# A change to a kernel

A Trainium2 kernel in raw Bass. Each change is traced through the code before it is run; then its result is given, and at the end why.

## The inputs

From the reference program:

~~~python
kernel_name = 'mk_seq_postln_d2_jaxref_r8_f2ff0c'
~~~

The reference program's inputs, by name, type and shape:

~~~text
L0_attn_x: float32 [2, 1024, 128]
L0_attn_Wq: float32 [128, 128]
L0_attn_bq: float32 [128]
L0_attn_Wk: float32 [128, 128]
L0_attn_bk: float32 [128]
L0_attn_Wv: float32 [128, 128]
L0_attn_bv: float32 [128]
L0_attn_Wo: float32 [128, 128]
L0_attn_bo: float32 [128]
L0_ffn_Wr: float32 [128, 8]
L0_ffn_br: float32 [8]
L0_ffn_W1: float32 [8, 128, 256]
L0_ffn_b1: float32 [8, 256]
L0_ffn_W2: float32 [8, 256, 128]
L0_ffn_b2: float32 [8, 128]
L1_attn_q_a: float32 [16, 128, 64]
L1_attn_q_b: float32 [16, 64, 8]
L1_attn_k_a: float32 [16, 128, 64]
L1_attn_k_b: float32 [16, 64, 8]
L1_attn_v_w: float32 [128, 128]
L1_attn_v_b: float32 [128]
L1_attn_o_w: float32 [128, 128]
L1_attn_o_b: float32 [128]
L1_ffn_q_w: float32 [128, 128]
L1_ffn_q_b: float32 [128]
L1_ffn_k_w: float32 [128, 64]
L1_ffn_k_b: float32 [64]
L1_ffn_v_w: float32 [128, 64]
L1_ffn_v_b: float32 [64]
L1_ffn_o_w: float32 [128, 128]
L1_ffn_o_b: float32 [128]
L1_ffn_router_w: float32 [128, 8]
L1_ffn_router_b: float32 [8]
L1_ffn_w1: float32 [8, 128, 256]
L1_ffn_b1: float32 [8, 256]
L1_ffn_w2: float32 [8, 256, 128]
L1_ffn_b2: float32 [8, 128]
~~~

## The kernel

This version passes the check below. Parts that the changes do not touch are left out, as marked.

~~~python
from contextlib import ExitStack
import concourse.bass as bass
from concourse import mybir
ALU = mybir.AluOpType
ACT = mybir.ActivationFunctionType
AX = mybir.AxisListType
F32 = mybir.dt.float32
BF16 = mybir.dt.bfloat16
U32 = mybir.dt.uint32
I32 = mybir.dt.int32
P = 128
B, S, D = 2, 1024, 128
T = B * S
NT = T // P
TB = S // P
H = 16
NH = B * H
E = 8
F = 2 * D
FB = F // P
CH = 512
NCH = T // CH
TPC = CH // P
PARTS = 3
RING = 4
AHEAD = 2
Q = 32
LOWEST = -3.0e38
LN_EPS = 1e-5
RANK = 64
MIX = 0.3
class Attention:
    def __init__(self, layer, head_dim, scale_dim, causal):
        self.layer = layer
        self.hd = head_dim
        self.width = H * head_dim
# ... lines 37 to 63 left out
        self.chunks = len(self.by_key)
# ... lines 65 to 71 left out
    def query_diagonal(self, c):
        return self.causal and c < 2
ATTENTIONS = [Attention(0, 8, 8, True), Attention(1, 8, 8, True), Attention(2, 4, 4, False)]
def build(nc, inp, out):
    ctx = ExitStack()
    with ctx:
        def sb(name, shape, dt=F32):
            return ctx.enter_context(nc.sbuf_tensor(name, shape, dt))
        sems = {}
        def sem(name):
            if name not in sems:
                sems[name] = ctx.enter_context(nc.semaphore(name))
            return sems[name]
        qk_dram = [[nc.dram_tensor(f"{w}_parts_{a.layer}", (PARTS, B, a.width, S), BF16, kind="Internal").ap()
# ... lines 86 to 88 left out
        x_plus = sb("x_plus", [P, NT, D])
        acc = sb("acc", [P, NT, D])
# ... lines 91 to 109 left out
        heads_out = sb("heads_out", [P, NH * TB * 8])
        a_tok = sb("a_tok", [P, NT, D])
# ... lines 112 to 114 left out
        mean_var = sb("mean_var", [P, NT, 2])
        std = sb("std", [P, NT])
        rstd = sb("rstd", [P, NT])
# ... lines 118 to 135 left out
        bank = [ctx.enter_context(nc.psum_tensor(f"bank{i}", [P, CH], F32)) for i in range(8)]
        S1 = [bank[0], bank[1], bank[6]]
        S2 = [bank[2], bank[3], bank[5]]
        SUM = bank[4]
        OUT = bank[7]
        neg_ps = bank[7][0:PARTS * TB, 0:P // 2].bitcast(BF16)
        def kx_of(a):
            return kx if a.hd == 8 else kx4
        def v_of(a):
            return v_all[0 if a.hd == 8 else 1]
# ... lines 146 to 149 left out
        def loaded(eng, g):
            eng.wait_ge(sem(f"loaded_{g}"), 16 * len(groups[g]))
        def ge(eng, name, value):
            if isinstance(value, int) and value <= 0:
                return
            eng.wait_ge(sem(name), value)
        def qkv_weights(a):
            if a.layer == 0:
                return w_sb["wqT0"][:], w_sb["wkT0"][:], w_sb["wvT0"][:], w_sb["bv0"], w_sb["bq0"], w_sb["bk0"]
            if a.layer == 1:
                return w_eff[0][:], w_eff[1][:], w_sb["wvT1"][:], w_sb["bv1"], None, None
            return w_sb["wq2"][:], w_sb["wk2"][:], w_sb["wv2"][:], w_sb["bv2"], w_sb["bq2"], w_sb["bk2"]
        block = ctx.enter_context(nc.Block())
        def over_heads(eng, head):
            for slot in range(RING):
                head(0, slot)
            with eng.Fori(1, NH // RING - 1) as turn:
                for slot in range(RING):
                    head(turn, slot)
            for slot in range(RING):
                head(NH // RING - 1, slot)
        def turns_before(layer):
            return layer * (NH // RING)
        def is_first(n):
            return isinstance(n, int) and n == 0
        def is_last(turn, slot, ahead):
            return isinstance(turn, int) and RING * turn + slot + ahead >= NH
        @block.sync
        def _(sp):
            for c in range(NCH):
                sp.dma_start(x[:, TPC * c:TPC * (c + 1), :],
                             inp["x"][0].rearrange("(t p) d -> p t d", p=P)[:, TPC * c:TPC * (c + 1), :]
                             ).then_inc(sem("loaded_x"), 16)
            for g in groups:
                for n in groups[g]:
                    sp.dma_start(w_sb[n][:], inp[n][0]).then_inc(sem(f"loaded_{g}"), 16)
            def attention(a):
                L = a.layer
                C = a.chunks
                def store_parts(b):
                    for w in range(2):
                        sp.wait_ge(sem(f"part3_{L}"), (2 * b + w + 1) * (NCH // B))
                        for p in range(PARTS):
                            sp.dma_start(qk_dram[L][w][p, b], parts[w][0:a.width, p, S * b:S * (b + 1)]
                                         ).then_inc(sem(f"parts_out{b}_{L}"), 16)
                    sp.wait_ge(sem(f"parts_out{b}_{L}"), 16 * 2 * PARTS)
                def by_head(w):
                    return qk_dram[L][w].rearrange("c b (h d) t -> c (b h) d t", d=a.hd)
                def load_head(turn, slot):
                    n = RING * turn + slot
                    rows = PARTS * a.hd
                    for i in range(PARTS):
                        q = by_head(0)[i:i + 1, bass.ds(n, 1)].rearrange("c n d t -> (c n) d t").to_broadcast([PARTS, a.hd, S])
                        sp.dma_start(qx[rows * i:rows * (i + 1), slot, :], q).then_inc(sem(f"qk_in{slot}"), 16)
                        k = by_head(1)[:, bass.ds(n, 1)].rearrange("c n d t -> (c n) d t")
                        sp.dma_start(kx_of(a)[rows * i:rows * (i + 1), slot, :], k).then_inc(sem(f"qk_in{slot}"), 16)
                def load_max(turn, slot):
                    for p in range(PARTS):
                        sp.dma_start(qx[a.rows + p:a.rows + p + 1, slot, :],
                                     neg_rows[TB * p:TB * (p + 1), slot, :]).then_inc(sem(f"max_in{slot}"), 16)
                if L == 0:
                    sp.wait_ge(sem("constants"), CONSTANTS)
                store_parts(0)
                for n in range(AHEAD + 1):
                    load_head(0, n)
                store_parts(1)
                ge(sp, f"neg_rows_{L}", 1)
                load_max(0, 0)
                def head(turn, slot):
                    n = RING * turn + slot
                    if not is_last(turn, slot, 3):
                        ge(sp, f"scores_k_{L}", C * n)
                        load_head(turn + (slot + 3) // RING, (slot + 3) % RING)
                    if not is_last(turn, slot, 1):
                        ge(sp, f"neg_rows_{L}", n + 2)
                        load_max(turn + (slot + 1) // RING, (slot + 1) % RING)
                over_heads(sp, head)
            for a in ATTENTIONS:
                attention(a)
            for c in range(NCH):
                sp.wait_ge(sem("normed_4"), c + 1)
                sp.dma_start(out.rearrange("(t p) d -> p t d", p=P)[:, TPC * c:TPC * (c + 1), :],
                             x[:, TPC * c:TPC * (c + 1), :]).then_inc(sem("stored"), 16)
            sp.wait_ge(sem("stored"), 16 * NCH)
        @block.gpsimd
        def _(pool):
            made = [0]
            def constant(ins):
                made[0] += 1
                ins.then_inc(sem("constants"), 1)
            constant(nc.gpsimd.memset(ident[:], 0.0))
            constant(nc.gpsimd.memset(ident16[:], 0.0))
            constant(nc.gpsimd.memset(mask16[:], 0.0))
            pool.wait_ge(sem("constants"), made[0])
            for m in (ident, ident16):
                constant(nc.gpsimd.affine_select(out=m[:], in_=m[:], compare_op=ALU.not_equal, fill=1.0, base=0,
# ... lines 246 to 254 left out
            constant(nc.gpsimd.iota(iota_i[:], pattern=[[1, E]], base=0, channel_multiplier=0))
            pool.wait_ge(sem("constants"), made[0])
            constant(nc.gpsimd.tensor_copy(iota[:], iota_i[:]))
            assert made[0] == CONSTANTS
            def add_bias(L):
                loaded(pool, f"attn{L}")
                if L == 0:
                    pool.wait_ge(sem("loaded_x"), 16 * NCH)
                else:
                    pool.wait_ge(sem(f"normed_{2 * L}"), NCH)
                for c in range(NCH):
                    t = slice(TPC * c, TPC * (c + 1))
                    nc.gpsimd.tensor_tensor(x_plus[:, t, :], x[:, t, :],
                                            w_sb[f"bo{L}"][:].unsqueeze(1).to_broadcast([P, TPC, D]), ALU.add
                                            ).then_inc(sem(f"x_plus_{L}"), 1)
            def attention(a):
                L = a.layer
                C = a.chunks
                def apart(name, value):
                    if not isinstance(value, int):
                        value = pool.to_reg(value)
                        pool.wait_ge(sem("constants"), CONSTANTS)
                    ge(pool, name, value)
                def take_v(turn, slot):
                    n = RING * turn + slot
                    ge(pool, f"pv_{L}", C * (n - 3))
                    nc.gpsimd.tensor_copy(v_head[:, slot, :, 0:a.dv],
                                          v_of(a)[:, bass.ds(n, 1), :, :].rearrange("p n t d -> p (n t) d")
                                          ).then_inc(sem(f"v_head_{L}"), 1)
                def split_max(turn, slot):
                    n = RING * turn + slot
                    whole_m, rest_m = neg_max[:, slot, :], neg_rest[:, slot % 2, :]
                    ge(pool, f"neg_ps_{L}", n - 3)
                    apart(f"neg_max_{L}", n + 1)
                    nc.gpsimd.tensor_copy(neg_parts[:, slot, 0, :], whole_m).then_inc(sem(f"neg_parts_{L}"), 1)
                    pool.wait_ge(sem(f"neg_parts_{L}"), 4 * n + 1)
                    nc.gpsimd.tensor_tensor(rest_m, whole_m, neg_parts[:, slot, 0, :], ALU.subtract
                                            ).then_inc(sem(f"neg_parts_{L}"), 1)
                    apart(f"neg_parts_{L}", 4 * n + 2)
                    nc.gpsimd.tensor_copy(neg_parts[:, slot, 1, :], rest_m).then_inc(sem(f"neg_parts_{L}"), 1)
                    pool.wait_ge(sem(f"neg_parts_{L}"), 4 * n + 3)
                    nc.gpsimd.tensor_tensor(neg_parts[:, slot, 2, :], rest_m, neg_parts[:, slot, 1, :], ALU.subtract
                                            ).then_inc(sem(f"neg_parts_{L}"), 1)
                pool.wait_ge(sem(f"v_all_{L}"), NCH)
                for n in range(AHEAD):
                    take_v(0, n)
                for n in range(AHEAD):
                    split_max(0, n)
                def add_quarters(n, parity):
                    q = by_quarter[:, parity, :, :, 0:a.dv]
                    pool.wait_ge(sem(f"by_quarter_{L}"), n + 1)
                    if not a.causal:
                        ge(pool, f"normalised_{L}", 2 * (n - 1))
                        nc.gpsimd.tensor_tensor(
                            total[:, parity, :, 0:a.dv].rearrange("p (half t) d -> p t half d", half=2),
                            q[:, :, 0:4:2, :], q[:, :, 1:4:2, :], ALU.add).then_inc(sem(f"total_{L}"), 1)
                        return
                    ge(pool, f"total_{L}", a.adds * n)
                    nc.gpsimd.tensor_tensor(pairs[:], q[:, :, 0, :], q[:, :, 1, :], ALU.add
                                            ).then_inc(sem(f"total_{L}"), 1)
                    pool.wait_ge(sem(f"total_{L}"), a.adds * n + 1)
                    ge(pool, f"normalised_{L}", 2 * (n - 1))
                    nc.gpsimd.tensor_tensor(total[:, parity, 4:8, :], pairs[:], q[:, :, 2, :], ALU.add
                                            ).then_inc(sem(f"total_{L}"), 1)
                    nc.gpsimd.tensor_copy(total[:, parity, 0:4, :], q[:, :, 3, :]).then_inc(sem(f"total_{L}"), 1)
                def mask(turn, slot, which):
                    n = RING * turn + slot
                    c = a.masked[which]
                    p = probs[:, (C * slot + c) % a.probs_ring, :].rearrange("p (t q) -> p t q", q=P)
                    apart(f"probs_{L}", C * n + c + 1)
                    nc.gpsimd.affine_select(out=p, in_=p, compare_op=ALU.is_ge, fill=0.0, base=0,
                                            pattern=[[0, 4], [1, P]], channel_multiplier=-1
                                            ).then_inc(sem(f"masked_{L}"), 1)
# ... lines 328 to 333 left out
                    if not is_first(RING * turn + slot):
                        add_quarters(RING * turn + slot - 1, (slot + 1) % 2)
                    if a.causal:
                        mask(turn, slot, 1)
                    if not is_last(turn, slot, AHEAD):
                        split_max(*ahead)
                over_heads(pool, head)
                add_quarters(NH - 1, (NH - 1) % 2)
            def gather_heads(a):
                pool.wait_ge(sem(f"normalised_{a.layer}"), 2 * NH)
                src = heads_out[:, 0:NH * TB * a.hd].rearrange("p (b h t d) -> p b h t d", b=B, h=H, t=TB)
                for t in range(NT):
                    nc.gpsimd.tensor_copy(a_tok[:, t, 0:a.width].rearrange("p (h d) -> p h d", h=H),
                                          src[:, t // TB, :, t % TB, :]).then_inc(sem(f"a_tok_{a.layer}"), 1)
            for a in ATTENTIONS:
                if a.layer < 2:
                    add_bias(a.layer)
                attention(a)
                gather_heads(a)
        @block.scalar
        def _(act):
            def transposed(k):
                for c in range(NCH):
                    act.wait_ge(sem(f"xT_ps_{k}"), c + 1)
                    nc.scalar.activation(xT[:, CH * c:CH * (c + 1)], bank[c % 2][:], ACT.Copy
                                         ).then_inc(sem(f"xT_{k}"), 1)
            def effective_weights():
                for w in range(2):
                    act.wait_ge(sem("w_eff_ps"), w + 1)
                    nc.scalar.activation(w_eff[w][:], bank[6 + w][:, 0:D], ACT.Copy).then_inc(sem("w_eff"), 1)
            def qkv(a):
                L = a.layer
                wd = a.width
                *_, bq, bk = qkv_weights(a)
                items = [(b, w, c) for b in range(B) for w in range(2) for c in range(NCH // B)]
                def second(m):
                    b, w, c = items[m]
                    t = slice(S * b + CH * c, S * b + CH * (c + 1))
                    act.wait_ge(sem(f"rest_{L}"), m + 1)
                    nc.scalar.activation(parts[w][0:wd, 1, t], rest[0:wd, m % 2, :], ACT.Copy
                                         ).then_inc(sem(f"part2_{L}"), 1)
                for m, (b, w, c) in enumerate(items):
                    t = slice(S * b + CH * c, S * b + CH * (c + 1))
                    act.wait_ge(sem(f"qk_ps_{L}"), m + 1)
                    if m >= 2:
                        act.wait_ge(sem(f"rest_{L}"), m - 1)
                    bias = (bq, bk)[w]
                    kw = {} if bias is None else {"bias": bias[0:wd, :]}
                    nc.scalar.activation(whole[0:wd, m % 2, :], bank[2 + m % 2][0:wd, :], ACT.Identity, **kw
                                         ).then_inc(sem(f"part1_{L}"), 1)
                    nc.scalar.activation(parts[w][0:wd, 0, t], bank[2 + m % 2][0:wd, :], ACT.Identity, **kw
                                         ).then_inc(sem(f"part1_{L}"), 1)
                    if m >= 1:
                        second(m - 1)
                second(len(items) - 1)
            def attention(a):
                L = a.layer
                C = a.chunks
                def rows(turn, slot):
                    n = RING * turn + slot
                    act.wait_ge(sem(f"neg_ps_{L}"), n + 1)
                    ge(act, f"max_in{slot}", 16 * PARTS * (turns_before(L) + turn))
                    nc.scalar.activation(neg_rows[:, slot, :], neg_ps, ACT.Copy
                                         ).then_inc(sem(f"neg_rows_{L}"), 1)
                def take_sums(n, parity):
                    act.wait_ge(sem(f"pv_{L}"), C * (n + 1))
                    ge(act, f"out_{L}", n - 1)
                    nc.scalar.activation(sums[:, parity, :], SUM[:], ACT.Copy).then_inc(sem(f"sums_{L}"), 1)
                def take_out(n, parity):
                    act.wait_ge(sem(f"out_{L}"), n + 1)
                    ge(act, f"total_{L}", a.adds * (n - 1))
                    nc.scalar.activation(by_quarter[:, parity, :, :, 0:a.dv],
                                         OUT[:].rearrange("p (t g c) -> p t g c", t=4, g=4)[:, :, :, 0:a.dv],
                                         ACT.Copy).then_inc(sem(f"by_quarter_{L}"), 1)
                rows(0, 0)
                def head(turn, slot):
                    n = RING * turn + slot
                    for k, batch in enumerate(a.batches):
                        for c in batch:
                            act.wait_ge(sem(f"scores_k_{L}"), C * n + c + 1)
                            ge(act, f"pv_{L}", C * n + c - a.probs_ring + 1)
                            nc.scalar.activation(probs[:, (C * slot + c) % a.probs_ring, :],
                                                 S2[a.bank_of[c]][:], ACT.Exp, scale=a.scale
                                                 ).then_inc(sem(f"probs_{L}"), 1)
                        if k == 0 and not is_last(turn, slot, 1):
                            rows(turn + (slot + 1) // RING, (slot + 1) % RING)
                        if k == 0 and not is_first(n):
                            take_sums(n - 1, (slot + 1) % 2)
                        if k == 1 and not is_first(n):
                            take_out(n - 1, (slot + 1) % 2)
                over_heads(act, head)
                take_sums(NH - 1, (NH - 1) % 2)
                take_out(NH - 1, (NH - 1) % 2)
            def projected(a):
                for c in range(NCH):
                    act.wait_ge(sem(f"aT_ps_{a.layer}"), c + 1)
                    nc.scalar.activation(aT[0:a.width, CH * c:CH * (c + 1)], bank[c % 2][0:a.width, :], ACT.Copy
                                         ).then_inc(sem(f"aT_{a.layer}"), 1)
            def mla():
                for c in range(NCH):
                    act.wait_ge(sem("mla_ps"), c + 1)
                    nc.scalar.activation(xT[:, CH * c:CH * (c + 1)], bank[2 + c % 2][:], ACT.Identity,
                                         bias=w_sb["bo2"][:, 0:1]).then_inc(sem("mla"), 1)
            def deviation(k):
                act.wait_ge(sem("var"), k)
                nc.scalar.activation(std[:], std[:], ACT.Sqrt).then_inc(sem("std"), 1)
            def experts(f):
                act.wait_ge(sem(f"route_in_{f}"), 1)
                if f == 0:
                    nc.scalar.activation(small[:, 0, :], small[:, 0, :], ACT.Exp).then_inc(sem(f"route_exp_{f}"), 1)
                else:
                    nc.scalar.activation(logits[:], logits[:], ACT.Exp).then_inc(sem(f"route_exp_{f}"), 1)
                for c in range(NCH):
                    act.wait_ge(sem(f"gateT_ps_{f}"), c + 1)
                    nc.scalar.activation(gateT[:, CH * c:CH * (c + 1)], bank[4 + c][0:E, :], ACT.Copy
                                         ).then_inc(sem(f"gateT_{f}"), 1)
                for m in range(NCH * E):
                    act.wait_ge(sem(f"hid_ps_{f}"), m + 1)
                    if m >= 2:
                        act.wait_ge(sem(f"y_ps_{f}"), m - 1)
                    for fb in range(FB):
                        e = m % E
                        nc.scalar.activation(hidden[:, m % 2, fb, :], bank[2 * (m % 2) + fb][:],
                                             ACT.Relu if f == 0 else ACT.Gelu,
                                             bias=w_sb[f"b1_{f}"][:, FB * e + fb:FB * e + fb + 1]
                                             ).then_inc(sem(f"hid_{f}"), 1)
            effective_weights()
            loaded(act, "attn0")
            transposed(0)
            qkv(ATTENTIONS[0])
            attention(ATTENTIONS[0])
            projected(ATTENTIONS[0])
            deviation(1)
            transposed(1)
            loaded(act, "ffn0")
            experts(0)
            deviation(2)
            transposed(2)
            qkv(ATTENTIONS[1])
            attention(ATTENTIONS[1])
            projected(ATTENTIONS[1])
            deviation(3)
            transposed(3)
            loaded(act, "attn2")
            qkv(ATTENTIONS[2])
            attention(ATTENTIONS[2])
            projected(ATTENTIONS[2])
            mla()
            loaded(act, "ffn1")
            experts(1)
            deviation(4)
        @block.vector
        def _(dve):
            linked = [0]
            def link(ins):
                linked[0] += 1
                ins.then_inc(sem("vector_chain"), 1)
                dve.wait_ge(sem("vector_chain"), linked[0])
            def v_out(a, c):
                L = a.layer
# ... lines 494 to 502 left out
            def qkv(a):
                L = a.layer
                wd = a.width
                items = [(b, w, c) for b in range(B) for w in range(2) for c in range(NCH // B)]
                def third(m):
                    b, w, c = items[m]
                    t = slice(S * b + CH * c, S * b + CH * (c + 1))
                    dve.wait_ge(sem(f"part2_{L}"), m + 1)
                    nc.vector.tensor_tensor(parts[w][0:wd, 2, t], rest[0:wd, m % 2, :], parts[w][0:wd, 1, t],
                                            ALU.subtract).then_inc(sem(f"part3_{L}"), 1)
                if L == 0:
                    dve.wait_ge(sem("constants"), CONSTANTS)
                for m, (b, w, c) in enumerate(items):
                    t = slice(S * b + CH * c, S * b + CH * (c + 1))
                    dve.wait_ge(sem(f"part1_{L}"), 2 * m + 2)
                    if m >= 2:
                        dve.wait_ge(sem(f"part3_{L}"), m - 1)
                    nc.vector.tensor_tensor(rest[0:wd, m % 2, :], whole[0:wd, m % 2, :], parts[w][0:wd, 0, t],
                                            ALU.subtract).then_inc(sem(f"rest_{L}"), 1)
                    if m >= 1:
                        third(m - 1)
                    if m % 2 == 1:
                        v_out(a, m // 2)
                third(len(items) - 1)
            def attention(a):
                L = a.layer
                C = a.chunks
                def find_max(turn, slot, c):
                    n = RING * turn + slot
                    s1 = S1[a.bank_of[c]]
                    dve.wait_ge(sem(f"scores_q_{L}"), C * n + c + 1)
                    if c == 0:
                        ge(dve, f"neg_max_{L}", n - 3)
                    if a.query_diagonal(c):
                        ins = nc.vector.tensor_reduce(tile_max[:, slot, 4 * c:4 * c + 4, 0],
                                                      s1[:].rearrange("p (t k) -> p t k", k=P), AX.X, ALU.max)
                    else:
                        at = 0
                        for i, first, count in a.by_query[c]:
                            which = (1 if a.causal else 0) + first // 4
                            ins = nc.vector.tensor_reduce(tile_max[:, slot, i, which:which + 1],
                                                          s1[:, at:at + P * count], AX.X, ALU.max)
                            at += P * count
                    ins.then_inc(sem(f"max_taken_{L}"), 1)
                def combine_max(turn, slot):
                    n = RING * turn + slot
                    dve.wait_ge(sem(f"max_taken_{L}"), C * (n + 1))
                    ge(dve, f"neg_parts_{L}", 4 * (n - 3))
                    nc.vector.tensor_reduce(neg_max[:, slot, :], tile_max[:, slot, :, 0:a.maxima], AX.X, ALU.max,
                                            negate=True).then_inc(sem(f"neg_max_{L}"), 1)
                def normalise(n, parity):
                    o = total[:, parity, :, 0:a.dv]
                    dve.wait_ge(sem(f"total_{L}"), a.adds * (n + 1))
                    nc.vector.reciprocal(den_inv[:, parity, :], o[:, :, 0]).then_inc(sem(f"normalised_{L}"), 1)
                    dve.wait_ge(sem(f"normalised_{L}"), 2 * n + 1)
                    nc.vector.tensor_tensor(
                        heads_out[:, bass.ds(n * (TB * a.hd), TB * a.hd)].rearrange("p (t d) -> p t d", d=a.hd),
                        o[:, :, 1:a.dv], den_inv[:, parity, :].unsqueeze(2).to_broadcast([P, TB, a.hd]), ALU.mult
                        ).then_inc(sem(f"normalised_{L}"), 1)
                for n in range(AHEAD):
                    for c in range(C):
                        find_max(0, n, c)
                    combine_max(0, n)
                def head(turn, slot):
                    n = RING * turn + slot
                    for k, batch in enumerate(a.batches):
                        if not is_last(turn, slot, AHEAD):
                            for c in batch:
                                find_max(turn + (slot + AHEAD) // RING, (slot + AHEAD) % RING, c)
                    if not is_last(turn, slot, AHEAD):
                        combine_max(turn + (slot + AHEAD) // RING, (slot + AHEAD) % RING)
                    if not is_first(n):
                        normalise(n - 1, (slot + 1) % 2)
                over_heads(dve, head)
                normalise(NH - 1, (NH - 1) % 2)
            def layer_norm(k, chunk_sum):
                for c in range(NCH):
                    chunk_sum(c)
                for t in range(NT):
                    ins = nc.vector.bn_stats(stats[:, t, :], x_plus[:, t, :])
                link(ins)
                for t in range(NT):
                    ins = nc.vector.bn_aggr(mean_var[:, t, :], stats[:, t, :])
                link(ins)
                nc.vector.tensor_scalar(std[:], mean_var[:, :, 1], LN_EPS, None, ALU.add
                                        ).then_inc(sem("var"), 1)
                dve.wait_ge(sem("std"), k)
                link(nc.vector.reciprocal(rstd[:], std[:]))
                for t in range(NT):
                    ins = nc.vector.tensor_scalar(x[:, t, :], x_plus[:, t, :], mean_var[:, t, 0:1], rstd[:, t:t + 1],
                                                  ALU.subtract, ALU.mult)
                    if t % TPC == TPC - 1:
                        ins.then_inc(sem(f"normed_{k}"), 1)
            def after_attention(a):
                L = a.layer
                def chunk_sum(c):
                    t = slice(TPC * c, TPC * (c + 1))
                    dve.wait_ge(sem(f"x_plus_{L}"), c + 1)
                    dve.wait_ge(sem(f"o_ps_{L}"), c + 1)
                    nc.vector.tensor_tensor(x_plus[:, t, :], bank[2 + c % 2][:].rearrange("p (t d) -> p t d", d=D),
                                            x_plus[:, t, :], ALU.add).then_inc(sem(f"summed_{L}"), 1)
                    dve.wait_ge(sem(f"summed_{L}"), c + 1)
                layer_norm(2 * L + 1, chunk_sum)
            def bcast(ap):
                return ap.unsqueeze(2).to_broadcast([P, NT, E])
            def experts(f):
                loaded(dve, f"ffn{f}")
                dve.wait_ge(sem(f"logits_ps_{f}"), 1)
                link(nc.vector.tensor_tensor(logits[:], bank[6][:, 0:NT * E].rearrange("p (t e) -> p t e", e=E),
# ... lines 612 to 641 left out
                for i, w in enumerate((w1, w2)):
                    link(nc.vector.tensor_tensor(pick[:, i], iota[:].unsqueeze(1).to_broadcast([P, NT, E]),
                                                 bcast(top_f[:, :, i]), ALU.is_equal))
                    link(nc.vector.tensor_tensor(pick[:, i], pick[:, i], bcast(w), ALU.mult))
                nc.vector.tensor_tensor(gate[:], pick[:, 0], pick[:, 1], ALU.add).then_inc(sem(f"gate_{f}"), 1)
                dve.wait_ge(sem(f"gate_{f}"), 1)
                for c in range(NCH):
                    dve.wait_ge(sem(f"gb_ps_{f}"), c + 1)
                    nc.vector.tensor_copy(acc[:, TPC * c:TPC * (c + 1), :],
                                          bank[4 + c][:].rearrange("p (t d) -> p t d", d=D)
                                          ).then_inc(sem(f"gb_{f}"), 1)
                dve.wait_ge(sem(f"gb_{f}"), NCH)
                for m in range(NCH * E):
                    c, e = m // E, m % E
                    dve.wait_ge(sem(f"y_ps_{f}"), m + 1)
                    ge(dve, f"y_taken_{f}", m)
                    for t in range(TPC):
                        tile = TPC * c + t
                        ins = nc.vector.scalar_tensor_tensor(acc[:, tile, :], bank[4 + m % 2][:, P * t:P * (t + 1)],
                                                             gate[:, tile, e:e + 1], acc[:, tile, :],
                                                             ALU.mult, ALU.add)
                    ins.then_inc(sem(f"y_taken_{f}"), 1)
                def chunk_sum(c):
                    t = slice(TPC * c, TPC * (c + 1))
                    if f == 0:
                        link(nc.vector.tensor_tensor(x_plus[:, t, :], x[:, t, :], acc[:, t, :], ALU.add))
                    else:
                        xt = x[:, t, :].rearrange("p t d -> p (t d)")
                        xp = x_plus[:, t, :].rearrange("p t d -> p (t d)")
                        link(nc.vector.scalar_tensor_tensor(xp, acc[:, t, :].rearrange("p t d -> p (t d)"), MIX, xt,
                                                            ALU.mult, ALU.add))
                        link(nc.vector.tensor_tensor(xp, xp, xt, ALU.add))
                dve.wait_ge(sem(f"y_taken_{f}"), NCH * E)
                layer_norm(2 * f + 2, chunk_sum)
            loaded(dve, "attn0")
            qkv(ATTENTIONS[0])
            attention(ATTENTIONS[0])
            after_attention(ATTENTIONS[0])
            experts(0)
            loaded(dve, "attn1")
# ... lines 682 to 685 left out
            qkv(ATTENTIONS[2])
            attention(ATTENTIONS[2])
            experts(1)
        @block.tensor
        def _(pe):
            mm = nc.tensor.matmul
            def transpose_x(k):
                for c in range(NCH):
                    if k == 0:
                        pe.wait_ge(sem("loaded_x"), 16 * NCH)
                    else:
                        pe.wait_ge(sem(f"normed_{k}"), c + 1)
                    if c >= 2:
                        pe.wait_ge(sem(f"xT_{k}"), c - 1)
                    for t in range(TPC):
                        ins = nc.tensor.transpose(bank[c % 2][:, P * t:P * (t + 1)], x[:, TPC * c + t, :], ident[:])
                    ins.then_inc(sem(f"xT_ps_{k}"), 1)
            def effective_weights():
                loaded(pe, "low_rank")
                for w, (a_n, b_n) in enumerate((("q_aT", "q_b"), ("k_aT", "k_b"))):
                    for h in range(H):
                        ins = mm(bank[6 + w][:, 8 * h:8 * h + 8], w_sb[a_n][:, h, :], w_sb[b_n][:, h, :],
                                 start=True, stop=True)
                    ins.then_inc(sem("w_eff_ps"), 1)
                pe.wait_ge(sem("w_eff"), 2)
            def qkv(a, k):
                L = a.layer
                wd = a.width
                wq, wk, wv, *_ = qkv_weights(a)
                items = [(b, w, c) for b in range(B) for w in range(2) for c in range(NCH // B)]
                pe.wait_ge(sem(f"xT_{k}"), NCH)
                for m, (b, w, c) in enumerate(items):
                    if m >= 2:
                        pe.wait_ge(sem(f"part1_{L}"), 2 * (m - 1))
                    mm(bank[2 + m % 2][0:wd, :], (wq, wk)[w], xT[:, S * b + CH * c:S * b + CH * (c + 1)],
                       start=True, stop=True).then_inc(sem(f"qk_ps_{L}"), 1)
                    if m % 2 == 1:
                        cv = m // 2
                        ge(pe, f"v_all_{L}", cv - 1)
                        for t in range(TPC):
                            tile = TPC * cv + t
                            ins = mm(bank[4 + cv % 2][:, P * t:P * t + wd], xT[:, P * tile:P * (tile + 1)], wv,
                                     start=True, stop=True)
                        ins.then_inc(sem(f"v_ps_{L}"), 1)
            def attention(a):
                L = a.layer
                C = a.chunks
                K, KM = a.rows, a.rows_m
# ... lines 734 to 763 left out
                def max_rows(turn, slot):
                    n = RING * turn + slot
                    pe.wait_ge(sem(f"neg_parts_{L}"), 4 * (n + 1))
                    ge(pe, f"by_quarter_{L}", n - 2)
                    nc.tensor.transpose(neg_ps, neg_parts[:, slot].rearrange("p c t -> p (c t)"), ident16[:]
                                        ).then_inc(sem(f"neg_ps_{L}"), 1)
# ... lines 770 to 790 left out
                def turn_sums(n, parity):
                    pe.wait_ge(sem(f"sums_{L}"), n + 1)
                    ge(pe, f"by_quarter_{L}", n)
                    if not (isinstance(n, int) and n == NH - 1):
                        pe.wait_ge(sem(f"neg_rows_{L}"), min(n + 3, NH) if isinstance(n, int) else n + 3)
                    for i in range(4):
                        ins = nc.tensor.transpose(OUT[:, P * i:P * (i + 1)], sums[:, parity, P * i:P * (i + 1)], ident[:])
                    ins.then_inc(sem(f"out_{L}"), 1)
# ... lines 799 to 825 left out
            def transpose_a(a, c):
                for t in range(TPC):
                    pe.wait_ge(sem(f"a_tok_{a.layer}"), TPC * c + t + 1)
                    if t == 0:
                        ge(pe, f"aT_{a.layer}", c - 1)
                    ins = nc.tensor.transpose(bank[c % 2][0:a.width, P * t:P * (t + 1)],
                                              a_tok[:, TPC * c + t, 0:a.width], ident[:])
                ins.then_inc(sem(f"aT_ps_{a.layer}"), 1)
            def project(a):
                L = a.layer
                transpose_a(a, 0)
                for c in range(NCH):
                    if c + 1 < NCH:
                        transpose_a(a, c + 1)
                    pe.wait_ge(sem(f"aT_{L}"), c + 1)
                    if c >= 2:
                        pe.wait_ge(sem(f"summed_{L}"), c - 1)
                    for t in range(TPC):
                        tile = TPC * c + t
                        ins = mm(bank[2 + c % 2][:, P * t:P * (t + 1)], aT[:, P * tile:P * (tile + 1)],
                                 w_sb[f"woT{L}"][:], start=True, stop=True)
                    ins.then_inc(sem(f"o_ps_{L}"), 1)
            def project_mla(a):
                transpose_a(a, 0)
                for c in range(NCH):
                    if c + 1 < NCH:
                        transpose_a(a, c + 1)
                    pe.wait_ge(sem(f"aT_{a.layer}"), c + 1)
                    ge(pe, "mla", c - 1)
                    mm(bank[2 + c % 2][:], w_sb["wo2"][:], aT[0:a.width, CH * c:CH * (c + 1)], start=True, stop=True
                       ).then_inc(sem("mla_ps"), 1)
            def experts(f):
                loaded(pe, f"ffn{f}")
                pe.wait_ge(sem("xT_1" if f == 0 else "mla"), NCH)
                for t in range(NT):
                    ins = mm(bank[6][:, E * t:E * (t + 1)], xT[:, P * t:P * (t + 1)], w_sb[f"wr_{f}"][:],
                             start=True, stop=True)
                ins.then_inc(sem(f"logits_ps_{f}"), 1)
                def up(m):
                    c, e = m // E, m % E
                    ge(pe, f"hid_{f}", 2 * (m - 1))
                    for fb in range(FB):
                        ins = mm(bank[2 * (m % 2) + fb][:], w_sb[f"w1_{f}"][:, e, P * fb:P * (fb + 1)],
                                 xT[:, CH * c:CH * (c + 1)], start=True, stop=True)
                    ins.then_inc(sem(f"hid_ps_{f}"), 1)
                def down(m):
                    e = m % E
                    if m < 2:
                        pe.wait_ge(sem(f"gb_{f}"), NCH)
                    ge(pe, f"y_taken_{f}", m - 1)
                    pe.wait_ge(sem(f"hid_{f}"), 2 * (m + 1))
                    for t in range(TPC):
                        for fb in range(FB):
                            ins = mm(bank[4 + m % 2][:, P * t:P * (t + 1)], hidden[:, m % 2, fb, P * t:P * (t + 1)],
                                     w_sb[f"w2_{f}"][:, e, fb, :], start=fb == 0, stop=fb == FB - 1)
                    ins.then_inc(sem(f"y_ps_{f}"), 1)
                pe.wait_ge(sem(f"gate_{f}"), 1)
                for c in range(NCH):
                    for t in range(TPC):
                        ins = nc.tensor.transpose(bank[4 + c][0:E, P * t:P * (t + 1)], gate[:, TPC * c + t, :], ident[:])
                    ins.then_inc(sem(f"gateT_ps_{f}"), 1)
                for c in range(NCH):
                    pe.wait_ge(sem(f"gateT_{f}"), c + 1)
                    for t in range(TPC):
                        tile = TPC * c + t
                        ins = mm(bank[4 + c][:, P * t:P * (t + 1)], gateT[:, P * tile:P * (tile + 1)],
                                 w_sb[f"b2_{f}"][:], start=True, stop=True)
                    ins.then_inc(sem(f"gb_ps_{f}"), 1)
                up(0)
                for m in range(NCH * E):
                    if m + 1 < NCH * E:
                        up(m + 1)
                    down(m)
            pe.wait_ge(sem("constants"), CONSTANTS)
            effective_weights()
            loaded(pe, "attn0")
            transpose_x(0)
            qkv(ATTENTIONS[0], 0)
            attention(ATTENTIONS[0])
            project(ATTENTIONS[0])
            transpose_x(1)
            experts(0)
            transpose_x(2)
            loaded(pe, "attn1")
            qkv(ATTENTIONS[1], 2)
            attention(ATTENTIONS[1])
            project(ATTENTIONS[1])
            transpose_x(3)
            loaded(pe, "attn2")
            qkv(ATTENTIONS[2], 3)
            attention(ATTENTIONS[2])
            project_mla(ATTENTIONS[2])
            experts(1)
CONSTANTS = 14
def kernel(**inputs):
# ... lines 921 to 928 left out
    def give(name, a, group):
        a = np.ascontiguousarray(a)
        arrays["in_" + name] = a
        inp[name] = (nc.dram_tensor("in_" + name, a.shape, _mybir.dt.from_np(a.dtype), kind="ExternalInput").ap(), group)
    def over_tokens(row):
        return np.broadcast_to(row.reshape(1, -1), (P, row.size))
# ... lines 935 to 947 left out
    def experts(f, wr, br, w1, b1, w2, b2):
        give(f"wr_{f}", g[wr], f"ffn{f}")
        give(f"br_{f}", over_tokens(g[br]), f"ffn{f}")
        give(f"w1_{f}", g[w1].transpose(1, 0, 2), f"ffn{f}")
        give(f"b1_{f}", g[b1].reshape(E * FB, P).T, f"ffn{f}")
        give(f"w2_{f}", g[w2].reshape(E, FB, P, D).transpose(2, 0, 1, 3), f"ffn{f}")
        give(f"b2_{f}", g[b2], f"ffn{f}")
# ... lines 955 to 970 left out
    out = nc.dram_tensor("out_x", (T, D), F32, kind="ExternalOutput").ap()
# ... lines 972 to 975 left out
~~~

## The check

Each version is built for the chip and then run in the instruction-level simulator with its race detector on. The run must end, and the outputs must be finite and agree with the reference within bounds. A version can fail by a data race, a semaphore race, a deadlock, NaN or inf, wrong values, a read of memory that it has not written, or a refusal by the build. The simulator fills memory that was never written with NaN and refuses most reads of bytes that still belong to an earlier tile.

## Change 1, to the kernel above

~~~diff
--- before.py
+++ after.py
@@ -21,6 +21,8 @@
 CH = 512
 NCH = T // CH
 TPC = CH // P
+BY_SEQUENCE = ((0, 1), (2, 3))
+LAST_APART = ((0, 1, 2), (3,))
 PARTS = 3
 RING = 4
 AHEAD = 2
@@ -267,6 +269,11 @@
                     nc.gpsimd.tensor_tensor(x_plus[:, t, :], x[:, t, :],
                                             w_sb[f"bo{L}"][:].unsqueeze(1).to_broadcast([P, TPC, D]), ALU.add
                                             ).then_inc(sem(f"x_plus_{L}"), 1)
+            def gather_heads(a, tiles):
+                src = heads_out[:, 0:NH * TB * a.hd].rearrange("p (b h t d) -> p b h t d", b=B, h=H, t=TB)
+                for t in tiles:
+                    nc.gpsimd.tensor_copy(a_tok[:, t, 0:a.width].rearrange("p (h d) -> p h d", h=H),
+                                          src[:, t // TB, :, t % TB, :]).then_inc(sem(f"a_tok_{a.layer}"), 1)
             def attention(a):
                 L = a.layer
                 C = a.chunks
@@ -337,23 +344,21 @@
                         mask(turn, slot, 1)
                     if not is_last(turn, slot, AHEAD):
                         split_max(*ahead)
+                    if isinstance(turn, int) and turn > 0:
+                        pool.wait_ge(sem(f"normalised_{L}"), NH)
+                        gather_heads(a, range(slot * TB // RING, (slot + 1) * TB // RING))
                 over_heads(pool, head)
                 add_quarters(NH - 1, (NH - 1) % 2)
-            def gather_heads(a):
-                pool.wait_ge(sem(f"normalised_{a.layer}"), 2 * NH)
-                src = heads_out[:, 0:NH * TB * a.hd].rearrange("p (b h t d) -> p b h t d", b=B, h=H, t=TB)
-                for t in range(NT):
-                    nc.gpsimd.tensor_copy(a_tok[:, t, 0:a.width].rearrange("p (h d) -> p h d", h=H),
-                                          src[:, t // TB, :, t % TB, :]).then_inc(sem(f"a_tok_{a.layer}"), 1)
+                pool.wait_ge(sem(f"normalised_{L}"), 2 * NH)
+                gather_heads(a, range(TB, NT))
             for a in ATTENTIONS:
                 if a.layer < 2:
                     add_bias(a.layer)
                 attention(a)
-                gather_heads(a)
         @block.scalar
         def _(act):
-            def transposed(k):
-                for c in range(NCH):
+            def transposed(k, chunks):
+                for c in chunks:
                     act.wait_ge(sem(f"xT_ps_{k}"), c + 1)
                     nc.scalar.activation(xT[:, CH * c:CH * (c + 1)], bank[c % 2][:], ACT.Copy
                                          ).then_inc(sem(f"xT_{k}"), 1)
@@ -361,7 +366,7 @@
                 for w in range(2):
                     act.wait_ge(sem("w_eff_ps"), w + 1)
                     nc.scalar.activation(w_eff[w][:], bank[6 + w][:, 0:D], ACT.Copy).then_inc(sem("w_eff"), 1)
-            def qkv(a):
+            def qkv(a, k):
                 L = a.layer
                 wd = a.width
                 *_, bq, bk = qkv_weights(a)
@@ -373,6 +378,8 @@
                     nc.scalar.activation(parts[w][0:wd, 1, t], rest[0:wd, m % 2, :], ACT.Copy
                                          ).then_inc(sem(f"part2_{L}"), 1)
                 for m, (b, w, c) in enumerate(items):
+                    if m == len(items) // B:
+                        transposed(k, BY_SEQUENCE[1])
                     t = slice(S * b + CH * c, S * b + CH * (c + 1))
                     act.wait_ge(sem(f"qk_ps_{L}"), m + 1)
                     if m >= 2:
@@ -434,9 +441,10 @@
                     act.wait_ge(sem("mla_ps"), c + 1)
                     nc.scalar.activation(xT[:, CH * c:CH * (c + 1)], bank[2 + c % 2][:], ACT.Identity,
                                          bias=w_sb["bo2"][:, 0:1]).then_inc(sem("mla"), 1)
-            def deviation(k):
-                act.wait_ge(sem("var"), k)
-                nc.scalar.activation(std[:], std[:], ACT.Sqrt).then_inc(sem("std"), 1)
+            def deviation(k, g, chunks):
+                group = slice(TPC * chunks[0], TPC * (chunks[-1] + 1))
+                act.wait_ge(sem("var"), 2 * (k - 1) + g + 1)
+                nc.scalar.activation(std[:, group], std[:, group], ACT.Sqrt).then_inc(sem("std"), 1)
             def experts(f):
                 act.wait_ge(sem(f"route_in_{f}"), 1)
                 if f == 0:
@@ -448,6 +456,8 @@
                     nc.scalar.activation(gateT[:, CH * c:CH * (c + 1)], bank[4 + c][0:E, :], ACT.Copy
                                          ).then_inc(sem(f"gateT_{f}"), 1)
                 for m in range(NCH * E):
+                    if m == E * LAST_APART[1][0] + 4:
+                        deviation(2 * f + 2, 0, LAST_APART[0])
                     act.wait_ge(sem(f"hid_ps_{f}"), m + 1)
                     if m >= 2:
                         act.wait_ge(sem(f"y_ps_{f}"), m - 1)
@@ -459,29 +469,31 @@
                                              ).then_inc(sem(f"hid_{f}"), 1)
             effective_weights()
             loaded(act, "attn0")
-            transposed(0)
-            qkv(ATTENTIONS[0])
+            transposed(0, BY_SEQUENCE[0])
+            qkv(ATTENTIONS[0], 0)
             attention(ATTENTIONS[0])
             projected(ATTENTIONS[0])
-            deviation(1)
-            transposed(1)
+            for g, chunks in enumerate(BY_SEQUENCE):
+                deviation(1, g, chunks)
+                transposed(1, chunks)
             loaded(act, "ffn0")
             experts(0)
-            deviation(2)
-            transposed(2)
-            qkv(ATTENTIONS[1])
+            transposed(2, BY_SEQUENCE[0])
+            deviation(2, 1, LAST_APART[1])
+            qkv(ATTENTIONS[1], 2)
             attention(ATTENTIONS[1])
             projected(ATTENTIONS[1])
-            deviation(3)
-            transposed(3)
+            deviation(3, 0, BY_SEQUENCE[0])
+            transposed(3, BY_SEQUENCE[0])
+            deviation(3, 1, BY_SEQUENCE[1])
             loaded(act, "attn2")
-            qkv(ATTENTIONS[2])
+            qkv(ATTENTIONS[2], 3)
             attention(ATTENTIONS[2])
             projected(ATTENTIONS[2])
             mla()
             loaded(act, "ffn1")
             experts(1)
-            deviation(4)
+            deviation(4, 1, LAST_APART[1])
         @block.vector
         def _(dve):
             linked = [0]
@@ -575,20 +587,22 @@
                         normalise(n - 1, (slot + 1) % 2)
                 over_heads(dve, head)
                 normalise(NH - 1, (NH - 1) % 2)
-            def layer_norm(k, chunk_sum):
-                for c in range(NCH):
+            def layer_norm(k, g, chunks, chunk_sum):
+                for c in chunks:
                     chunk_sum(c)
-                for t in range(NT):
+                tiles = range(TPC * chunks[0], TPC * (chunks[-1] + 1))
+                group = slice(tiles[0], tiles[-1] + 1)
+                for t in tiles:
                     ins = nc.vector.bn_stats(stats[:, t, :], x_plus[:, t, :])
                 link(ins)
-                for t in range(NT):
+                for t in tiles:
                     ins = nc.vector.bn_aggr(mean_var[:, t, :], stats[:, t, :])
                 link(ins)
-                nc.vector.tensor_scalar(std[:], mean_var[:, :, 1], LN_EPS, None, ALU.add
+                nc.vector.tensor_scalar(std[:, group], mean_var[:, group, 1], LN_EPS, None, ALU.add
                                         ).then_inc(sem("var"), 1)
-                dve.wait_ge(sem("std"), k)
-                link(nc.vector.reciprocal(rstd[:], std[:]))
-                for t in range(NT):
+                dve.wait_ge(sem("std"), 2 * (k - 1) + g + 1)
+                link(nc.vector.reciprocal(rstd[:, group], std[:, group]))
+                for t in tiles:
                     ins = nc.vector.tensor_scalar(x[:, t, :], x_plus[:, t, :], mean_var[:, t, 0:1], rstd[:, t:t + 1],
                                                   ALU.subtract, ALU.mult)
                     if t % TPC == TPC - 1:
@@ -602,7 +616,8 @@
                     nc.vector.tensor_tensor(x_plus[:, t, :], bank[2 + c % 2][:].rearrange("p (t d) -> p t d", d=D),
                                             x_plus[:, t, :], ALU.add).then_inc(sem(f"summed_{L}"), 1)
                     dve.wait_ge(sem(f"summed_{L}"), c + 1)
-                layer_norm(2 * L + 1, chunk_sum)
+                for g, chunks in enumerate(BY_SEQUENCE):
+                    layer_norm(2 * L + 1, g, chunks, chunk_sum)
             def bcast(ap):
                 return ap.unsqueeze(2).to_broadcast([P, NT, E])
             def experts(f):
@@ -651,8 +666,21 @@
                                           bank[4 + c][:].rearrange("p (t d) -> p t d", d=D)
                                           ).then_inc(sem(f"gb_{f}"), 1)
                 dve.wait_ge(sem(f"gb_{f}"), NCH)
+                def chunk_sum(c):
+                    t = slice(TPC * c, TPC * (c + 1))
+                    dve.wait_ge(sem(f"y_taken_{f}"), E * (c + 1))
+                    if f == 0:
+                        link(nc.vector.tensor_tensor(x_plus[:, t, :], x[:, t, :], acc[:, t, :], ALU.add))
+                    else:
+                        xt = x[:, t, :].rearrange("p t d -> p (t d)")
+                        xp = x_plus[:, t, :].rearrange("p t d -> p (t d)")
+                        link(nc.vector.scalar_tensor_tensor(xp, acc[:, t, :].rearrange("p t d -> p (t d)"), MIX, xt,
+                                                            ALU.mult, ALU.add))
+                        link(nc.vector.tensor_tensor(xp, xp, xt, ALU.add))
                 for m in range(NCH * E):
                     c, e = m // E, m % E
+                    if m == E * LAST_APART[1][0] + 2:
+                        layer_norm(2 * f + 2, 0, LAST_APART[0], chunk_sum)
                     dve.wait_ge(sem(f"y_ps_{f}"), m + 1)
                     ge(dve, f"y_taken_{f}", m)
                     for t in range(TPC):
@@ -661,18 +689,7 @@
                                                              gate[:, tile, e:e + 1], acc[:, tile, :],
                                                              ALU.mult, ALU.add)
                     ins.then_inc(sem(f"y_taken_{f}"), 1)
-                def chunk_sum(c):
-                    t = slice(TPC * c, TPC * (c + 1))
-                    if f == 0:
-                        link(nc.vector.tensor_tensor(x_plus[:, t, :], x[:, t, :], acc[:, t, :], ALU.add))
-                    else:
-                        xt = x[:, t, :].rearrange("p t d -> p (t d)")
-                        xp = x_plus[:, t, :].rearrange("p t d -> p (t d)")
-                        link(nc.vector.scalar_tensor_tensor(xp, acc[:, t, :].rearrange("p t d -> p (t d)"), MIX, xt,
-                                                            ALU.mult, ALU.add))
-                        link(nc.vector.tensor_tensor(xp, xp, xt, ALU.add))
-                dve.wait_ge(sem(f"y_taken_{f}"), NCH * E)
-                layer_norm(2 * f + 2, chunk_sum)
+                layer_norm(2 * f + 2, 1, LAST_APART[1], chunk_sum)
             loaded(dve, "attn0")
             qkv(ATTENTIONS[0])
             attention(ATTENTIONS[0])
@@ -689,8 +706,8 @@
         @block.tensor
         def _(pe):
             mm = nc.tensor.matmul
-            def transpose_x(k):
-                for c in range(NCH):
+            def transpose_x(k, chunks):
+                for c in chunks:
                     if k == 0:
                         pe.wait_ge(sem("loaded_x"), 16 * NCH)
                     else:
@@ -713,8 +730,12 @@
                 wd = a.width
                 wq, wk, wv, *_ = qkv_weights(a)
                 items = [(b, w, c) for b in range(B) for w in range(2) for c in range(NCH // B)]
-                pe.wait_ge(sem(f"xT_{k}"), NCH)
                 for m, (b, w, c) in enumerate(items):
+                    if m % (len(items) // B) == 0:
+                        transpose_x(k, BY_SEQUENCE[b])
+                        pe.wait_ge(sem(f"xT_{k}"), (b + 1) * (NCH // B))
+                    if m == 0 and L > 0:
+                        pe.wait_ge(*((sem("y_taken_0"), NCH * E) if L == 1 else (sem("summed_1"), NCH)))
                     if m >= 2:
                         pe.wait_ge(sem(f"part1_{L}"), 2 * (m - 1))
                     mm(bank[2 + m % 2][0:wd, :], (wq, wk)[w], xT[:, S * b + CH * c:S * b + CH * (c + 1)],
@@ -899,18 +920,15 @@
             pe.wait_ge(sem("constants"), CONSTANTS)
             effective_weights()
             loaded(pe, "attn0")
-            transpose_x(0)
             qkv(ATTENTIONS[0], 0)
             attention(ATTENTIONS[0])
             project(ATTENTIONS[0])
-            transpose_x(1)
+            transpose_x(1, range(NCH))
             experts(0)
-            transpose_x(2)
             loaded(pe, "attn1")
             qkv(ATTENTIONS[1], 2)
             attention(ATTENTIONS[1])
             project(ATTENTIONS[1])
-            transpose_x(3)
             loaded(pe, "attn2")
             qkv(ATTENTIONS[2], 3)
             attention(ATTENTIONS[2])
~~~

### Trace

1. The diff, hunk by hunk.
- Constants: `BY_SEQUENCE` and `LAST_APART` group the four chunks.
- Pool: `gather_heads(a, tiles)` copies 8 tiles inside turn 7 and 8 after the loop (`heads_out`, `a_tok`).
- Scalar: `transposed(k, chunks)`; the second half moves to `m == 4` of `qkv`. `deviation(k, g, chunks)` works on part of `std`, once at `m == 28` of `experts`.
- Vector: `layer_norm(k, g, chunks, ...)`, called for g=0 at `m == 26` of `experts` and for g=1 after; touches `stats`, `mean_var`, `std`, `rstd`, `x`, `x_plus`.
- Tensor: `transpose_x(k, chunks)` moves into `qkv` (banks 0, 1), with new waits on `y_taken_0` or `summed_1`.

2. Pool gather, early half. `turn > 0` with an int turn holds only for turn NH//RING - 1 = 7. Slots 0..3 give tiles 0-1, 2-3, 4-5, 6-7, so `t // TB` is 0 and only heads 0..15 are read. `normalised` rises by 2 per head, so 32 means heads 0..15 written. Do later vector writes touch this? With hd 8, head 27 starts at column 27*64 = 1728, above column 1024; with hd 4, 864 above 512. Disjoint. The wait cannot block: `add_quarters(27)` already asks for `normalised` 52.

3. Late half: `wait_ge(normalised, 2 * NH)`, then tiles 8..15. `a_tok` counts 8 + 8 = 16, in tile order, and PE's wait for `TPC * c + t + 1` names the matching tile. Is an early `a_tok` write of layer 1 able to meet a layer 0 transpose? PE finished `project` of layer 0 before the scores that feed any layer 1 `normalised`. Closed by `pool.wait_ge(sem(f"normalised_{L}"), NH)`.

4. Counts of `var` and `std`. The wait value is 2(k-1)+g+1: k=1 gives 1, 2; k=2 gives 3, 4; k=3 gives 5, 6; k=4 gives 7, 8. The scalar program order is (1,0), (1,1), (2,0) inside `experts(0)`, (2,1), (3,0), (3,1), (4,0) inside `experts(1)`, (4,1). The vector order is the same. One engine increments each semaphore.

5. Norm 1 and norm 3 against `project`. Vector does `chunk_sum(0)`, `chunk_sum(1)`, then waits on `std` while scalar must first finish `projected`. Does PE need `summed` 3 for that? `transpose_a(3)` is issued at c=2 before `summed >= 1`; at c=3 PE needs `summed >= 2`, already given. All four `aT_ps` arrive, scalar reaches the deviation, and vector continues with chunks 2, 3. For k=1 scalar's `transposed(1, (0,1))` needs only `normed_1` 2 through PE. It then performs (1,1). PE's c=2 transpose asks for `normed_1` 3 and `xT_1` 1. No cycle.

6. The `experts` interleaving. Vector at m=26 has issued `y_taken` up to 26; `chunk_sum(c)` waits for 8, 16, 24. It then waits on `std`. Scalar must pass m=27: `hid_ps` 28 comes from `up(27)`, issued before `down(26)`; `y_ps` 26 comes from `down(25)`, which needs `y_taken` 24. Scalar therefore reaches m=28 and meets `var`. PE's `down(27)` needs `y_taken` 26, also present. No cycle.

7. Data of that norm. It reads `acc` chunks 0..2, complete at `y_taken` 24, while m=24..31 write only chunk 3. It writes `x` tiles 0..11. Could someone still read old `x`? Experts read `xT`; the k=1 or k=3 transposes ended before their `xT` copies, which precede the logits. Pool's `add_bias(1)` waits for `normed_2` 4. The last chunk's `x` and `x_plus` are separate tiles. `stats`, `mean_var`, `rstd` are sliced by the same group, and each same-engine read follows a `link`; the Trainium skill's vector page says DRAIN alone does not make such a read safe, so these links matter and remain.

8. Norm 2, second part. PE completes `down(31)` with `y_taken` 30, then transposes chunks 0, 1 on `normed_2` 1 and 2, available from the first part. Scalar runs `transposed(2, (0,1))`, then deviation (2,1). Vector issues `var` 4 after m=31 without needing the transposes. PE then waits `y_taken_0` 32, reachable because both `y_ps` are given.
For k=3, scalar does (3,0), `transposed(3, (0,1))`, (3,1); PE has left `project` by then. PE waits `summed_1` 4, which vector emits before `var` 6. No cycle.

9. PSUM banks once the old `xT >= NCH` wait is gone. For L=1, `qkv` writes banks 2, 3, last read by scalar in `hidden`; `down(31)` waited for `hid` 64. Banks 4, 5 were read by vector as y; `y_taken_0` 32 closes them. Banks 0, 1 fall under the same `hid` wait. For L=2, banks 2, 3 held `o_ps`, read by vector; `summed_1` NCH closes them. Banks 4, 5 were read by scalar in attention, before its `aT` increments on which PE waited. Banks 0, 1 held `aT_ps`, and `aT` 4 was waited for. The PSUM page's collision rule by bank and quadrant is respected.

10. `qkv` loop with the second transposition. Items 0..3 are b=0: q and k read `xT` columns 0..1023, and v at m=1, 3 reads chunks 0, 1. At m=4 PE transposes chunks 2, 3 into banks 0, 1 after `xT` 1 and 2, then waits for 4. Does scalar reach its m=4? At m=3 it needs `qk_ps` 4, `rest` 2, then `second(2)` needs `rest` 3. Vector's m=2 needs `part1` 6 and `part3` 1; `third(0)` needs `part2` 1, given at scalar's m=1. Vector's printed `v_out(a, 0)` call falls at m=1, after PE's v matmuls of that trip; its body is left out. Scalar then runs `transposed(k, (2, 3))`. PE's m=5 needs `part1` 8, issued at scalar's m=3. Scalar writes `xT` 1024..2047 while PE's earlier items read only the first half.

11. `xT` overwrites. For k=2 the readers were the experts' matmuls; scalar waits on `xT_ps_2`, incremented by a later PE instruction, and the TensorE page states that matmuls complete in program order. For k=3 the same holds against layer 1 `qkv`. `mla` is unchanged.

12. Names and shapes. `pe.wait_ge(*(...))` receives a semaphore and a value. Group slices are 0:8, 8:16, 0:12, 12:16. All of scalar's printed `qkv`, `transposed` and `deviation` callers carry the new arguments. The vector calls on lines 682-685 are left out, but vector's `qkv` signature did not change. The `normed_4` stores read chunks not rewritten afterwards. No new memory or GpSimd PSUM access appears.

13. Weighing. No count, cycle or overlap failed. The riskiest new access is layer 1 `qkv` writing bank 4 without the full `normed_2`; `sem("y_taken_0"), NCH * E` closes it. Next is the norm at m=26, closed by `wait_ge(sem(f"y_taken_{f}"), E * (c + 1))`. The forecast is that the version passes.

Verdict before the run: it passes the check (chance of passing: 92 in 100).

### Result

The version passed the check.

## Why change 1 passed

A near version failed with a data race:

~~~text
PsumBankConflict: PSUM bank conflict (core 0): PE WRITE(bank4) and the earlier DVE READ(bank4) both use PSUM bank 4, partitions 0-31, and nothing orders them: the earlier instruction is DVE instruction #780 and engine PE is only synchronized with DVE instructions through #776.
[cut]
~~~

From that version to this one:

~~~diff
--- before.py
+++ after.py
@@ -735,4 +735,6 @@
                         transpose_x(k, BY_SEQUENCE[b])
                         pe.wait_ge(sem(f"xT_{k}"), (b + 1) * (NCH // B))
+                    if m == 0 and L > 0:
+                        pe.wait_ge(*((sem("y_taken_0"), NCH * E) if L == 1 else (sem("summed_1"), NCH)))
                     if m >= 2:
                         pe.wait_ge(sem(f"part1_{L}"), 2 * (m - 1))
~~~

The change could most easily have broken at PSUM bank 4 between `experts(0)` and layer 1's `qkv`. Vector reads expert result m=30 from `bank[4 + m % 2]`, bank 4. PE's last expert product, `down(31)`, waits only for `y_taken_0` 30, which covers m=0..29.

The old `pe.wait_ge(sem(f"xT_{k}"), NCH)` covered m=30 indirectly: four `xT_2` copies need four `normed_2`, and that norm followed `y_taken_0` 32. Now PE waits for `xT_2` 2 only. Chunks 0 and 1 are normalised before vector's m=26, so that wait says nothing of m=30. At m=1, `qkv` writes `bank[4 + cv % 2]` with cv=0, bank 4 again.

`pe.wait_ge(*((sem("y_taken_0"), NCH * E) ...))` asks for 32 and closes this. Without it, the message reports PE's write against DVE #780, with PE synchronized only through #776. The gap of four likely is the four instructions of m=30 (`TPC` = 4).

The `summed_1` branch closes a like gap for L=2: `project` waits for `summed_1` 2, while banks 2 and 3 still hold chunks 2 and 3. Its removal alone was not run.

The deciding rule, that different engines' accesses to one bank and quadrant must be ordered, stands in both the message and the Trainium skill's PSUM page.

The trace in hindsight. The forecast was right. Step 9 decided it: it asked what the dropped `xT >= NCH` wait had protected and named `y_taken_0` 32 for banks 4 and 5 and `summed_1` NCH for banks 2 and 3. Step 13 ranked the bank 4 write as the riskiest, the place where the near version fails. Step 10 rested partly on the left-out `v_out`, and step 9's remark on bank 5 in attention on the left-out bank assignment. The pass settles for the simulator the no-cycle arguments of steps 5, 6, 8 and 10; on a chip they are not run.

To carry over. When a wait for all chunks is narrowed to the first ones, list what the full count also ordered, here vector's last reads of PSUM banks that the next phase overwrites, and find a direct wait for each.
